# A change to a kernel

A Trainium2 kernel in raw Bass. Each change is traced through the code before it is run; then its result is given, and at the end why.

## The inputs

From the reference program:

~~~python
kernel_name = 'mk_early_fusion_d1_tok_img1024_r4_02913f'
~~~

The reference program's inputs, by name, type and shape:

~~~text
x: float32 [8, 256, 256, 3]
txt: float32 [8, 128, 256]
L0_tok_ccm: float32 [3, 3]
L0_tok_ccm_bias: float32 [3]
L0_tok_shifts: float32 [3, 16]
L0_tok_slopes: float32 [3, 16]
L0_tok_conv_w: float32 [3, 1]
L0_tok_conv_b: float32 [1]
L0_attn_W_DKV: float32 [256, 64]
L0_attn_W_UK: float32 [64, 256]
L0_attn_W_UV: float32 [64, 256]
L0_attn_W_UQ: float32 [256, 256]
L0_attn_W_O: float32 [256, 256]
L0_ffn_router_w: float32 [256, 8]
L0_ffn_w1: float32 [8, 256, 1024]
L0_ffn_w2: float32 [8, 1024, 256]
L0_ffn_bias: float32 [1, 1, 256]
~~~

## The kernel

This version passes the check below. Parts that the changes do not touch are left out, as marked.

~~~python
from contextlib import ExitStack
import numpy as np
import concourse.bass as bass
from concourse import mybir
F32 = mybir.dt.float32
F32R = mybir.dt.float32r
BF16 = mybir.dt.bfloat16
I32 = mybir.dt.int32
U32 = mybir.dt.uint32
ALU = mybir.AluOpType
ACT = mybir.ActivationFunctionType
AX_X = mybir.AxisListType.X
P = 128
B = 8
NT = 3
T = NT * P
DIM = 256
KC = DIM // P
LAT = 64
HEADS = 16
HD = DIM // HEADS
HALF = HEADS // 2
CH = 3
PTS = 16
E = 8
TOPK = 2
FFN = 1024
FC = FFN // P
TILES = B * NT
CAP = TILES * P // E
CT = CAP // P
SLOTS = TOPK * E * CAP
EPS = 1e-5
SCALE = 1.0 / np.sqrt(HD)
MASKED = -1.0e30
Q_PARTS = (0, 0, 0, 1, 1, 2)
K_PARTS = (0, 1, 2, 0, 1, 0)
MROW = len(Q_PARTS) * HD
MPARTS = 2
SROWS = MROW + MPARTS
GH = 4
# ... lines 42 to 48 stand in the diff
FAR = float(1 << 20)
NPRM = 9 + 3 + 48 + 48 + 3 + 1 + DIM
MAT_UK = KC * P + KC * DIM
MAT_WO = MAT_UK + 2 * DIM
NMAT = MAT_WO + KC * DIM + KC * E
def rows_to_all(ap, n):
    return bass.AP(tensor=ap.tensor, offset=ap.offset, ap=[[0, P], [1, n]])
def build(nc, x, txt, params, mats, w1, w2, out):
    slot_rows = nc.dram_tensor("slot_rows", [SLOTS, ROW], F32, kind="Internal").ap()
    with ExitStack() as ctx:
        def sb(name, shape, dt=F32, where=None):
            return (where or ctx).enter_context(nc.sbuf_tensor(name, shape, dt))
        banks = [ctx.enter_context(nc.psum_tensor(f"bank{i}", [P, 512], F32)) for i in range(2)]
        s_bank = ctx.enter_context(nc.psum_tensor("s_bank", [P, 3, 512], F32))
        t_bank = ctx.enter_context(nc.psum_tensor("t_bank", [P, 3, 512], F32))
        ident = sb("ident", [P, P])
        wr = [sb(f"wr{i}", [P, NW]) for i in range(2)]
        w_in = [ctx.enter_context(nc.semaphore(f"w_in{i}")) for i in range(2)]
        sent = [ctx.enter_context(nc.semaphore(f"sent{q}")) for q in range(2)]
        sent_last = ctx.enter_context(nc.semaphore("sent_last"))
        res_out = ctx.enter_context(nc.semaphore("res_out"))
        common = (ident, banks, s_bank, t_bank, sb)
        routed = (sent, sent_last, res_out)
        front(nc, common, wr, w_in, routed, x, txt, params, mats, w1, w2, slot_rows, out)
        experts(nc, common, wr, w_in, routed, w1, w2, slot_rows, out)
def front(nc, common, wr, w_in, routed, x, txt, params, mats, w1, w2, slot_rows, out):
    ident, banks, s_bank, t_bank, sb = common
    sent, sent_last, res_out = routed
    IT = NT - 1
    W = DIM
    KE = TOPK * E
    NG = 2
    FIRST, LAST = -1, 2 * B + 4
    def live(b):
        return 0 <= b < B
    def turn_live(n):
        return 0 <= n < 2 * B
    def late(b):
        return 2 <= b < B
    with ExitStack() as own:
        def buf(name, shape, dt=F32):
            return sb(name, shape, dt, own)
        def sem(name):
            return own.enter_context(nc.semaphore(name))
        hid = buf("hid", [P, B, NT, DIM])
# ... lines 94 to 100 left out
        flag_i = buf("flag_i", [1, 1], I32)
        prm = buf("prm", [P, NPRM])
        bias = prm[:, NPRM - DIM:NPRM]
        ccm_t = prm[:, 0:9]
        cbias = prm[:, 9:12]
        shift_t = prm[:, 12:60]
        slope_t = prm[:, 60:108]
        conv_t = prm[:, 108:111]
        convb_t = prm[:, 111:112]
        curve_w = buf("curve_w", [P, CH * PTS])
        minus_s = buf("minus_s", [P, CH])
        warm = buf("warm", [P, NT])
        less = buf("less", [P, MPARTS * HALF * T // P], BF16)
        mat = buf("mat", [P, NMAT])
        dkv = mat[:, 0:KC * P].rearrange("p (c n) -> p c n", c=KC)
        uq = mat[:, KC * P:KC * P + KC * DIM].rearrange("p (c n) -> p c n", c=KC)
        uk = mat[:, MAT_UK:MAT_UK + DIM]
        uv = mat[:, MAT_UK + DIM:MAT_WO]
        wo = mat[:, MAT_WO:MAT_WO + KC * DIM].rearrange("p (c n) -> p c n", c=KC)
        rw = mat[:, MAT_WO + KC * DIM:NMAT].rearrange("p (c e) -> p c e", c=KC)
        xin = [wr[q][:, 0:CH * IT * W].rearrange("p (c j w) -> p c j w", j=IT, c=CH) for q in range(2)]
        acc = wr[0][:, IT * W * CH:NW].rearrange("p (j w) -> p j w", j=IT)
        g = buf("g", [P, CH, IT, W])
        r = buf("r", [P, CH, IT, W])
        stats = buf("stats", [P, NT, 6])
        mv = buf("mv", [P, NT, 2])
        ve = buf("ve", [P, NT])
        rstd = buf("rstd", [P, NT])
        xn = buf("xn", [P, NT, DIM])
        xnT = buf("xnT", [P, KC, T])
        ckvT = buf("ckvT", [P, T])
        part = [[buf(f"part{k}{i}", [P, T], BF16) for i in range(3)] for k in range(4)]
        qs = [[buf(f"qs{q}{h}", [SROWS, HALF, T], BF16) for h in range(2)] for q in range(2)]
        ks = [[buf(f"ks{q}{h}", [SROWS, HALF, T], BF16) for h in range(2)] for q in range(2)]
        vb = [buf(f"vb{q}", [P, NT, HEADS, 32]) for q in range(2)]
        mx = buf("mx", [P, NG, NT, GH])
        ms = buf("ms", [P, NG, NT, MPARTS, GH], BF16)
        mT = buf("mT", [MPARTS * GH, NG, T], BF16)
        pt = buf("pt", [P, 4, 2, 2 * T])
        cx = buf("cx", [P, NG, T])
        rs = buf("rs", [P, NG, NT, GH])
        cxn = [buf(f"cxn{q}", [P, NT, P]) for q in range(2)]
        cn = buf("cn", [P, KC, T])
        tri = buf("tri", [P, P], BF16)
        ones = buf("ones", [P, P], BF16)
        iota_i = buf("iota_i", [P, TOPK, E], I32)
# ... lines 147 to 154 stand in the diff
        rstd2 = buf("rstd2", [P, NT])
        row = [buf(f"row{q}", [P, NT, ROW]) for q in range(2)]
        rowT = buf("rowT", [P, KC, T])
        logits = buf("logits", [P, NT, E])
        top = buf("top", [P, NT, 8])
        top_i = buf("top_i", [P, NT, 8], U32)
        top_f = buf("top_f", [P, NT, TOPK])
        shifted = buf("shifted", [P, NT, E])
        expd = buf("expd", [P, NT, E])
        ssum = buf("ssum", [P, NT])
        rsum = buf("rsum", [P, NT])
        etop = buf("etop", [P, NT, TOPK])
        oh = buf("oh", [P, NT, TOPK, E])
        ohb = buf("ohb", [P, NT, KE], BF16)
        seen = buf("seen", [P, NT + 1, KE], BF16)
        pick = buf("pick", [P, NT, TOPK, E])
        ranked = buf("ranked", [P, NT, TOPK, E])
        rank = buf("rank", [P, NT, TOPK])
        first = buf("first", [P, NT, TOPK])
        full = buf("full", [P, NT, TOPK])
        slot_f = buf("slot_f", [P, NT, TOPK])
        slot_i = [buf(f"slot_i{q}", [P, NT, TOPK], I32) for q in range(2)]
        consts = sem("consts")
        masks = sem("masks")
        ones_made = sem("ones_made")
        minus_made = sem("minus_made")
        minus_in = sem("minus_in")
        curve_made = sem("curve_made")
        warm_made = sem("warm_made")
        stack_soft = sem("stack_soft")
        routes_ready = sem("routes_ready")
        prm_in = sem("prm_in")
        mats_in = sem("mats_in")
        rest_in = sem("rest_in")
        text_in = [sem(f"text_in{i}") for i in range(2)]
        x_in = [sem(f"x_in{q}") for q in range(2)]
        empty_made = sem("empty_made")
        zeroed = sem("zeroed")
        prepared = sem("prepared")
        shifts_made = sem("shifts_made")
        g_base = sem("g_base")
        g_step = sem("g_step")
        relu_done = sem("relu_done")
        acc_step = sem("acc_step")
        more_step = sem("more_step")
# ... lines 200 to 255 left out
        PIECES = 4
        def logit_bank(b):
            return C[:, T:T + NT * E] if b < B - 2 else s_bank[:, 0, 0:NT * E]
        def rank_bank(b):
            return C[:, T:T + NT * KE] if b < B - 2 else s_bank[:, 1, 0:NT * KE]
        def project_bank(b, k):
            return s_bank[:, 2, :] if b == B - 1 and k else M[0]
        def rows_bank(b, c):
            return M[1] if b == B - 1 and c else M[0]
        EARLY = 2
        EARLY_ORDER = (((0, 0), (1, 0), (2, 0), (0, 1), (1, 1), (3, 0), (0, 2), (1, 2), (2, 1), (3, 1), (2, 2), (3, 2)),
                       tuple((k, i) for half in ((0, 1), (2, 3)) for i in range(3) for k in half))
        EARLY_BANKS = (("s0", "s1", "s2", "t0"), (1, "C", 1, "C"))
        def bank_of(key):
            if key == "C":
                return C
            return M[key] if key in (0, 1) else (s_bank if key[0] == "s" else t_bank)[:, int(key[1]), :]
        def qk_step(b, k, stage):
            return 12 * b + (EARLY_ORDER[b].index((k, stage)) if b < EARLY else 3 * k + stage) + 1
        def part_made(b, k, stage):
            if b == 0:
                mine = [(kk, i) for kk, i in EARLY_ORDER[0] if kk % 2 == k % 2]
                return (part_dve if k % 2 else part_sb), mine.index((k, stage)) + 1
            return part_sb, qk_step(b, k, stage) - 6
        def part_key(b, k):
            return EARLY_BANKS[b][k] if b < EARLY else 1
        def stack_count(b, half):
            return 16 * (NL * (b + 1) - (len(K_PARTS) if half == 0 else 0))
        def stack(queue, b, k, stage, landed=None):
            half, s = k // 2, k % 2
            dst = (ks if s else qs)[b % 2][half]
            queue.wait_ge(*part_made(b, k, stage))
            if b >= 2 and stage == 0:
                queue.wait_ge(t_ready, 12 * (2 * (b - 2) + half + 1))
            for at, piece in enumerate(K_PARTS if s else Q_PARTS):
                if piece == stage:
                    queue.dma_start(dst[at:MROW:len(Q_PARTS)], part[k][stage][:, :]).then_inc(landed or stack_in[half], 16)
        block = own.enter_context(nc.Block())
        @block.sync
        def _(sp):
            def load_x(b):
                if b >= 2:
                    sp.wait_ge(g_step, 6 * (b - 2) + 6)
                sp.dma_start(xin[b % 2].rearrange("p c j w -> p (c j w)"), x[b]).then_inc(x_in[b % 2], 16)
# ... lines 300 to 310 stand in the diff
                else:
                    sp.wait_ge(res_last, 1)
                sp.dma_start(out[b * T:(b + 1) * T, :].rearrange("(t p) d -> p t d", p=P),
                             hid[:, b, :, :]).then_inc(res_out, 16)
            load_x(0)
            sp.wait_ge(x_in[0], 16)
            sp.dma_start(mat[:, 0:MAT_WO], mats[:, 0:MAT_WO]).then_inc(mats_in, 16)
            load_x(1)
            sp.dma_start(mat[:, MAT_WO:NMAT], mats[:, MAT_WO:NMAT]).then_inc(rest_in, 16)
            sp.dma_start(hid[:, 1:B, NT - 1, :], txt[1:B].rearrange("b p d -> p b d")).then_inc(text_in[1], 16)
            load_x(2)
            for i in range(3):
                stack(sp, 0, 0, i)
            for i in range(3):
                for k in (2, 3):
                    stack(sp, 0, k, i)
            for n in range(FIRST, LAST):
                b = n // 2
                if n % 2 == 0:
                    if b + 1 == 1:
                        for i in range(3):
                            for k in (2, 3):
                                stack(sp, 1, k, i)
                    elif live(b + 1):
                        for i in range(3):
                            stack(sp, b + 1, 3, i)
                    if live(b + 2) and live(b + 4):
                        load_x(b + 4)
                    if live(b - 2):
                        store(b - 2)
                    if b + 2 == B:
                        sp.wait_ge(tok_done, B)
                        for i, w in enumerate(weight_layouts(w1, w2, 0)):
                            sp.dma_start(wr[i][:, :].rearrange("p (c f) -> p c f", f=w.shape[2]),
                                         w).then_inc(w_in[i], 16)
                else:
                    if b + 2 == 1:
                        for i in range(3):
                            for k in (0, 1):
                                stack(sp, 1, k, i)
                        load_x(3)
                    elif live(b + 2):
                        for k in range(3):
                            for i in range(3):
                                stack(sp, b + 2, k, i)
                if 0 <= n < PIECES:
                    empty_rows(n)
            for i in range(2):
                sp.wait_ge(w_in[i], 16)
            sp.wait_ge(zeroed, 16 * (PIECES + 1))
        @block.gpsimd
        def _(pool):
            pool.memset(ident[:, :], 0.0).then_inc(consts, 1)
            pool.memset(eps_t[:, :], EPS).then_inc(consts, 1)
            pool.memset(neg_half[:, :], -0.5).then_inc(consts, 1)
            pool.wait_ge(consts, 3)
            pool.affine_select(out=ident[:, :], in_=ident[:, :], compare_op=ALU.not_equal, fill=1.0, base=0,
                               pattern=[[-1, P]], channel_multiplier=1).then_inc(consts, 1)
            pool.wait_ge(consts, 4)
            pool.tensor_copy(ident_b[:, :], ident[:, :]).then_inc(consts, 1)
            pool.memset(less[:, :], -1.0).then_inc(minus_made, 1)
            pool.memset(minus_b[:, :], 0.0).then_inc(masks, 1)
            pool.memset(mask_q[:, :], 0.0).then_inc(masks, 1)
            pool.memset(mask_k[:, :], 0.0).then_inc(masks, 1)
            pool.wait_ge(masks, 3)
            pool.affine_select(out=minus_b[:, :], in_=minus_b[:, :], compare_op=ALU.not_equal, fill=-1.0, base=0,
                               pattern=[[-1, P]], channel_multiplier=1).then_inc(masks, 1)
            pool.affine_select(out=mask_q[:, :], in_=mask_q[:, :], compare_op=ALU.is_ge, fill=MASKED, base=0,
                               pattern=[[-1, P]], channel_multiplier=1).then_inc(masks, 1)
            pool.affine_select(out=mask_k[:, :], in_=mask_k[:, :], compare_op=ALU.is_ge, fill=MASKED, base=0,
                               pattern=[[1, P]], channel_multiplier=-1).then_inc(masks, 1)
            pool.wait_ge(prm_in, 16)
            pool.tensor_scalar(minus_s[:, :], shift_t.rearrange("p (c n) -> p c n", c=CH)[:, :, 0], -1.0, None,
                               ALU.mult).then_inc(shifts_made, 1)
            for c in range(CH):
# ... lines 386 to 394 stand in the diff
            pool.wait_ge(ones_made, 2)
            def rstds(b):
                pool.wait_ge(var_done, NT * b + NT)
                pool.tensor_tensor(ve[:, :], mv[:, :, 1], eps_t[:, :], ALU.add).then_inc(ve_done, 1)
                pool.wait_ge(ve_done, b + 1)
                pool.tensor_tensor(rstd[:, :], ve[:, :], neg_half[:, :], ALU.pow).then_inc(rstd_done, 1)
            def rstds2(b):
                pool.wait_ge(var2_done, NT * b + NT)
                pool.tensor_tensor(ve2[:, :], mv2[:, :, 1], eps_t[:, :], ALU.add).then_inc(ve2_done, 1)
                pool.wait_ge(ve2_done, b + 1)
                pool.tensor_tensor(rstd2[:, :], ve2[:, :], neg_half[:, :], ALU.pow).then_inc(rstd2_done, 1)
            def residual(b):
                pool.wait_ge(row_done, (NT + 1) * b + NT + 1)
                pool.tensor_tensor(hid[:, b, :, :], hid[:, b, :, :],
                                   bias.rearrange("p (o d) -> p o d", o=1).to_broadcast([P, NT, DIM]),
                                   ALU.add).then_inc(res_done, 1)
            def send(b, i):
                q, (k, t) = b % 2, divmod(i, NT)
                pool.indirect_dma_start(
                    out=slot_rows, out_offset=bass.IndirectOffsetOnAxis(ap=slot_i[q][:, t, k:k + 1], axis=0),
                    in_=row[q][:, t, :], in_offset=None, bounds_check=SLOTS - 1,
                    oob_is_err=False).then_inc(sent_last if b == B - 1 and k else sent[q], 16)
            def paced(n, p):
                if turn_live(n):
                    pool.wait_ge(exp_done, 3 * (4 * n + p) + 1)
            rstds(0)
            pool.memset(tri[:, :], 1.0).then_inc(routes_ready, 1)
            pool.memset(ones[:, :], 1.0).then_inc(routes_ready, 1)
            pool.memset(seen[:, :, :], 0.0).then_inc(routes_ready, 1)
            pool.iota(iota_i[:, :, :], pattern=[[0, TOPK], [1, E]], base=0,
                      channel_multiplier=0).then_inc(routes_ready, 1)
            pool.iota(base_i[:, :, :], pattern=[[E * CAP, TOPK], [CAP, E]], base=0,
                      channel_multiplier=0).then_inc(routes_ready, 1)
            for q in range(2):
                pool.memset(row[q][:, :, DIM + 1 + TOPK:ROW], 0.0).then_inc(routes_ready, 1)
            pool.wait_ge(routes_ready, 7)
            pool.affine_select(out=tri[:, :], in_=tri[:, :], compare_op=ALU.is_gt, fill=0.0, base=0,
                               pattern=[[1, P]], channel_multiplier=-1).then_inc(routes_ready, 1)
            pool.tensor_copy(iota_e[:, :, :], iota_i[:, :, :]).then_inc(routes_ready, 1)
            pool.tensor_copy(base[:, :, :], base_i[:, :, :]).then_inc(routes_ready, 1)
            for i in range(3):
                stack(pool, 0, 1, i, stack_soft)
            rstds(1)
            for n in range(FIRST, LAST):
                b = n // 2
# ... lines 440 to 450 left out
                else:
                    if live(b - 1):
                        rstds2(b - 1)
                    if b == 2:
                        pool.wait_ge(zeroed, 16 * (PIECES + 1))
# ... lines 456 to 471 left out
        def _(pe):
# ... lines 473 to 558 left out
            def project(b, k):
# ... lines 560 to 562 left out
                for at, t in enumerate((0, 1) if k == 0 else (2,)):
                    for c in range(KC):
                        mm = pe.matmul(dst[:, at * DIM:(at + 1) * DIM], cn[:, c, t * P:(t + 1) * P], wo[:, c, :],
# ... lines 566 to 598 left out
            def token_values(b, i, bank):
                take(bank, v_sb, 2 * b + i + 1)
                for at, t in enumerate((0, 1) if i == 0 else (2,)):
                    mm = pe.matmul(M[bank][:, at * DIM:(at + 1) * DIM], ckvT[:, t * P:(t + 1) * P], uv[:, :],
# ... lines 603 to 612 left out
            def router(b):
# ... lines 614 to 616 left out
                for t in range(NT):
                    for c in range(KC):
                        mm = pe.matmul(dst[:, t * E:(t + 1) * E], rowT[:, c, t * P:(t + 1) * P], rw[:, c, :],
# ... lines 620 to 751 left out
        def _(act):
# ... lines 753 to 821 left out
            def token_values(b, i, bank):
# ... lines 823 to 825 left out
                tiles = slice(0, 2) if i == 0 else slice(2, 3)
                src = M[bank][:, 0:(2 - i) * DIM].rearrange("p (t h d) -> p t h d", h=HEADS, d=HD)
                act.activation(vb[b % 2][:, tiles, :, 0:HD], src, ACT.Copy).then_inc(v_sb, 1)
# ... lines 829 to 930 left out
        def _(dve):
# ... lines 932 to 957 left out
            def normalise(n, grp):
# ... lines 959 to 963 left out
                by = rs[:, grp, :, :].rearrange("p j (h o) -> p j h o", o=1).to_broadcast([P, NT, GH, HD])
                dve.tensor_tensor(dst, src, by, ALU.mult).then_inc(cxn_done, 1)
            def residual(b, k):
                dve.wait_ge(wo_ps, 2 * b + k + 1)
                tiles = slice(0, 2) if k == 0 else slice(2, 3)
                src = project_bank(b, k)[:, 0:(2 - k) * DIM].rearrange("p (t d) -> p t d", d=DIM)
                dve.tensor_tensor(hid[:, b, tiles, :], hid[:, b, tiles, :], src, ALU.add).then_inc(hid_add, 1)
            def colours(b, i):
# ... lines 972 to 976 left out
                dve.scalar_tensor_tensor(out=g[:, d, :, :], in0=xin[b % 2][:, c, :, :],
                                         scalar=ccm_t[:, c * CH + d:c * CH + d + 1], in1=g[:, d, :, :],
                                         op0=ALU.mult, op1=ALU.add).then_inc(g_step, 1)
            def curve(b, channels=range(CH)):
                for c in channels:
                    dve.wait_ge(relu_done, CH * b + c + 1)
                    if c == 0:
                        dve.tensor_scalar(acc, r[:, 0, :, :], curve_w[:, 0:1], convb_t[:, 0:1],
                                          ALU.mult, ALU.add).then_inc(acc_step, 1)
                    else:
                        dve.wait_ge(acc_step, CH * b + c)
                        dve.scalar_tensor_tensor(out=acc, in0=r[:, c, :, :],
                                                 scalar=curve_w[:, c * PTS:c * PTS + 1], in1=acc,
                                                 op0=ALU.mult, op1=ALU.add).then_inc(acc_step, 1)
            def curve_rest(b):
                dve.wait_ge(acc_step, CH * b + CH)
                dve.sem_inc(passed, 1)
                with dve.If(more_points):
                    with dve.Fori(1, PTS) as i:
# ... lines 996 to 999 left out
                        for c in range(CH):
                            dve.wait_ge(more_step, done + CH + c)
                            dve.scalar_tensor_tensor(out=acc, in0=r[:, c, :, :],
                                                     scalar=curve_w[:, bass.ds(c * PTS + i, 1)], in1=acc,
                                                     op0=ALU.mult, op1=ALU.add).then_inc(more_step, 1)
# ... lines 1005 to 1037 left out
            def scaled2(b):
# ... lines 1039 to 1042 left out
                for t in range(NT):
                    dve.tensor_scalar(row[q][:, t, 0:DIM], hid[:, b, t, :], mv2[:, t, 0:1], rstd2[:, t:t + 1],
                                      ALU.subtract, ALU.mult).then_inc(row_done, 1)
                dve.tensor_copy(row[q][:, :, DIM:DIM + 1].bitcast(I32),
                                token[:, NT * b:NT * b + NT].rearrange("p (t o) -> p t o", o=1)).then_inc(row_done, 1)
            def choose(b):
# ... lines 1049 to 1053 left out
                dve.tensor_tensor(shifted[:, :, :], logits[:, :, :], top[:, :, 0:1].to_broadcast([P, NT, E]),
# ... lines 1055 to 1063 left out
            def mark(b):
                dve.wait_ge(step, steps[0])
                then(dve.tensor_copy(top_f[:, :, :], top_i[:, :, 0:TOPK]))
                for c in range(TOPK):
                    then(dve.tensor_tensor(oh[:, :, c, :], iota_e[:, 0:1, :].to_broadcast([P, NT, E]),
                                           top_f[:, :, c:c + 1].to_broadcast([P, NT, E]), ALU.is_equal), c == 1)
                then(dve.tensor_copy(ohb[:, :, :], oh[:, :, :, :].rearrange("p t k e -> p t (k e)")))
                for t in range(NT):
                    ins = dve.tensor_tensor(seen[:, t + 1, :], seen[:, t, :], ohb[:, t, :], ALU.add)
# ... lines 1073 to 1076 left out
            def weigh(b):
                q = b % 2
                dve.wait_ge(gate_exp, b + 1)
                then(dve.tensor_reduce(ssum[:, :], expd[:, :, :], AX_X, ALU.add), False)
# ... lines 1081 to 1083 left out
                then(dve.tensor_reduce(etop[:, :, :], pick[:, :, :, :], AX_X, ALU.add))
                then(dve.tensor_tensor(row[q][:, :, DIM + 1:DIM + 1 + TOPK], etop[:, :, :],
                                       rsum[:, :].rearrange("p (t o) -> p t o", o=1).to_broadcast([P, NT, TOPK]),
                                       ALU.mult), False)
                for t in range(NT):
                    then(dve.tensor_tensor(pick[:, t, :, :], base[:, :, :], oh[:, t, :, :], ALU.mult), t == NT - 1)
                then(dve.tensor_reduce(first[:, :, :], pick[:, :, :, :], AX_X, ALU.add), False)
                dve.wait_ge(rank_ps, b + 1)
                then(dve.tensor_copy(seen[:, 0, :], seen[:, NT, :]), False)
            def place(b):
                q = b % 2
                then(dve.tensor_reduce(rank[:, :, :], ranked[:, :, :, :], AX_X, ALU.add))
                then(dve.tensor_scalar(full[:, :, :], rank[:, :, :], float(CAP), FAR, ALU.is_ge, ALU.mult), False)
                then(dve.tensor_tensor(slot_f[:, :, :], rank[:, :, :], first[:, :, :], ALU.add))
                then(dve.tensor_tensor(slot_f[:, :, :], slot_f[:, :, :], full[:, :, :], ALU.add))
# ... lines 1099 to 1108 left out
            def last_residual(b):
                dve.wait_ge(row_done, (NT + 1) * b + NT + 1)
                dve.tensor_tensor(hid[:, b, :, :], hid[:, b, :, :],
                                  bias.rearrange("p (o d) -> p o d", o=1).to_broadcast([P, NT, DIM]),
                                  ALU.add).then_inc(res_last, 1)
# ... lines 1114 to 1208 left out
def s_region(bank, j, i):
    w = (j + 1) * P
    if j == 2:
        return bank[:, i, 0:w], w
    if j == 1:
        return bank[:, 2, i * w:(i + 1) * w], w
    return bank[:, i, T:T + P], w
def pair_region(bank, j):
    w = (j + 1) * P
    if j == 2:
        return bank[:, 0:2, 0:w]
    if j == 1:
        return bank[:, 2, :].rearrange("p (i c) -> p i c", i=2)
    return bank[:, 0:2, T:T + P]
def weight_layouts(w1, w2, e):
    return w1[e].rearrange("(c p) f -> p c f", p=P), w2[e].rearrange("(c p) d -> p c d", p=P)
def experts(nc, common, wr, w_in, routed, w1, w2, slot_rows, out):
    ident, banks, s_bank, t_bank, sb = common
    sent, sent_last, res_out = routed
    U = TOPK * E
    NX = 4
    with ExitStack() as own:
        def buf(name, shape, dt=F32):
            return sb(name, shape, dt, own)
        def sem(name):
            return own.enter_context(nc.semaphore(name))
        wh = [[buf(f"wh{i}{q}", [P, NW], F32R) for q in range(2)] for i in range(2)]
        wl = [[buf(f"wl{i}{q}", [P, NW], F32R) for q in range(2)] for i in range(2)]
        xr = [buf(f"xr{i}", [P, CT, ROW]) for i in range(NX)]
        xh = [buf(f"xh{k}", [P, KC, CAP], F32R) for k in range(TOPK)]
        xl = [buf(f"xl{k}", [P, KC, CAP], F32R) for k in range(TOPK)]
        h = [buf(f"h{i}", [P, CAP]) for i in range(2)]
        hh = buf("hh", [P, FC, CAP], F32R)
        hl = buf("hl", [P, FC, CAP], F32R)
        yo = [buf(f"yo{k}", [P, CT, DIM]) for k in range(TOPK)]
        w_split = [sem(f"w_split{i}") for i in range(2)]
        w_first = [sem(f"w_first{i}") for i in range(2)]
        x_in = [sem(f"e_x_in{i}") for i in range(NX)]
        x_ps = sem("x_ps")
        xh_done = sem("xh_done")
        xl_done = sem("xl_done")
        w_high = [sem(f"w_high{i}") for i in range(2)]
        h_ps = sem("h_ps")
        gelu_done = sem("gelu_done")
# ... lines 1253 to 1259 stand in the diff
        y_banks = [banks[0][:, 0:DIM], banks[1][:, 0:DIM], s_bank[:, KC, 0:DIM]]
        ROWS_AT = 4
        PIECE = 256
        PIECES = [slice(at, at + PIECE) for at in range(0, NW, PIECE)]
        def steps(u):
            return FC * u
        def last_in_bank(u, f):
            if f >= NH:
                return steps(u) + f - NH
            return steps(u - 1) + max(g for g in range(FC) if g % NH == f % NH)
        block = own.enter_context(nc.Block())
        def rows_of(dram, u):
            return dram.rearrange("(s t p) d -> s p t d", t=CT, p=P)[(u % TOPK) * E + u // TOPK]
        @block.sync
        def _(sp):
            def load_rows(u):
                sp.dma_start(xr[u % NX][:, :, :], rows_of(slot_rows, u)).then_inc(x_in[u % NX], 16)
            def load_weights(e, i):
                w = weight_layouts(w1, w2, e)[i]
                sp.wait_ge(w_split[i], 2 * e)
                sp.dma_start(wr[i][:, :].rearrange("p (c f) -> p c f", f=w.shape[2]), w).then_inc(w_in[i], 16)
            sp.wait_ge(sent[0], 16 * (B // 2) * NT * TOPK)
            sp.wait_ge(sent[1], 16 * ((B // 2) * NT * TOPK - NT))
            load_rows(0)
            sp.wait_ge(sent_last, 16 * NT)
            for u in range(1, NX):
                load_rows(u)
            for i in range(2):
                load_weights(1, i)
            for u in range(U):
                i, e = u % 2, u // 2 + 2
# ... lines 1291 to 1297 stand in the diff
            def split(e, i):
                q = e % 2
                pool.wait_ge(w_in[i], 16 * (e + 1))
                if e >= 2:
                    if i == 0:
                        pool.wait_ge(h_ps, steps(TOPK * (e - 1)))
                    else:
                        pool.wait_ge(y_ps, CT * TOPK * (e - 1))
                for cols in PIECES:
                    pool.tensor_copy(wh[i][q][:, cols], wr[i][:, cols]).then_inc(w_high[i], 1)
                pool.wait_ge(w_high[i], len(PIECES) * e)
                for cols in PIECES:
                    m = pool.tensor_tensor(wl[i][q][:, cols], wr[i][:, cols], wh[i][q][:, cols].bitcast(F32),
# ... lines 1311 to 1327 stand in the diff
            split(1, 0)
            split(1, 1)
            for u in range(U):
                if u:
                    add_rows(u - 1)
                e = (u + 3) // 2
# ... lines 1334 to 1340 stand in the diff
                act.wait_ge(x_ps, u + 1)
                if u >= 2:
                    act.wait_ge(h_ps, steps(u - 1))
                act.activation(xh[u % TOPK][:, :, :], x_banks, ACT.Copy).then_inc(xh_done, 1)
            def hidden(u, f):
                at = steps(u) + f
                act.wait_ge(h_ps, at + 1)
                act.activation(hh[:, f, :], h_banks[f % NH], ACT.Gelu_apprx_tanh)
                if at >= 2:
                    act.wait_ge(hl_done, at - 1)
                act.activation(h[f % 2][:, :], h_banks[f % NH], ACT.Gelu_apprx_tanh).then_inc(gelu_done, 1)
# ... lines 1352 to 1358 stand in the diff
                                   scale=xr[u % NX][:, t, DIM + 1 + k:DIM + 2 + k]).then_inc(y_sb, 1)
            def first_high(i):
                act.wait_ge(w_in[i], 16)
                for half in range(2):
                    cols = slice(half * NW // 2, (half + 1) * NW // 2)
                    act.activation(wh[i][0][:, cols], wr[i][:, cols], ACT.Copy).then_inc(w_first[i], 1)
            first_high(0)
            rows(0)
            first_high(1)
            rows(1)
            for f in range(FC):
                hidden(0, f)
            for u in range(U):
                for f in range(FC):
                    if u + 1 < U and f < FC - 1:
                        hidden(u + 1, f)
                    if u + 2 < U and f == ROWS_AT:
                        rows(u + 2)
                results(u)
                if u + 1 < U:
                    hidden(u + 1, FC - 1)
        @block.vector
        def _(dve):
            def rows(u):
                dve.wait_ge(xh_done, u + 1)
                dve.tensor_tensor(xl[u % TOPK][:, :, :], x_banks, xh[u % TOPK][:, :, :].bitcast(F32),
                                  ALU.subtract).then_inc(xl_done, 1)
            def hidden(u, f):
                at = steps(u) + f
                dve.wait_ge(gelu_done, at + 1)
                dve.tensor_tensor(hl[:, f, :], h[f % 2][:, :], hh[:, f, :].bitcast(F32),
                                  ALU.subtract).then_inc(hl_done, 1)
            for half in range(2):
                cols = slice(half * NW // 2, (half + 1) * NW // 2)
                dve.wait_ge(w_first[0], half + 1)
                dve.tensor_tensor(wl[0][0][:, cols], wr[0][:, cols], wh[0][0][:, cols].bitcast(F32),
                                  ALU.subtract).then_inc(w_split[0], 1)
            rows(0)
            rows(1)
            for f in range(FC):
                hidden(0, f)
            for u in range(U):
                for f in range(FC):
                    if u + 1 < U:
                        hidden(u + 1, f)
                    if u + 2 < U and f == ROWS_AT:
                        rows(u + 2)
        @block.tensor
        def _(pe):
            def transpose_rows(u):
                rows = xr[u % NX]
                pe.wait_ge(x_in[u % NX], 16 * (u // NX + 1))
                if u:
                    pe.wait_ge(xl_done, u)
                for t in range(CT):
                    for c in range(KC):
                        m = pe.transpose(s_bank[:, c, t * P:(t + 1) * P], rows[:, t, c * P:(c + 1) * P], ident[:, :])
                m.then_inc(x_ps, 1)
            def hidden(u, f):
                q, k = (u // TOPK) % 2, u % TOPK
                w1h, w1l = (w[0][q][:, :].rearrange("p (c f) -> p c f", c=KC) for w in (wh, wl))
                cols = slice(f * P, (f + 1) * P)
                if f == 0:
                    pe.wait_ge(xl_done, u + 1)
                    pe.wait_ge(w_split[0], 2 * (u // TOPK) + 2)
                if last_in_bank(u, f) >= 0:
                    pe.wait_ge(gelu_done, last_in_bank(u, f) + 1)
                parts = [(w, xx, c) for c in range(KC) for w, xx in ((w1h, xh[k]), (w1h, xl[k]), (w1l, xh[k]))]
                for i, (w, xx, c) in enumerate(parts):
# ... lines 1428 to 1440 stand in the diff
                    for i, (hx, w) in enumerate(((hh, w2h), (hh, w2l), (hl, w2h))):
                        m = pe.matmul(y_banks[t], hx[:, f, rows], w[:, f, :], start=(f == 0 and i == 0),
                                      stop=(f == FC - 1 and i == 2))
                    if f == FC - 1:
                        m.then_inc(y_ps, 1)
            transpose_rows(0)
# ... lines 1447 to 1459 stand in the diff
        a = np.asarray(a)
        rows = KC * P
        wide = np.zeros((rows, cols or a.shape[1]), a.dtype)
        wide[:a.shape[0], :a.shape[1]] = a
        return wide.reshape(KC, P, -1).transpose(1, 0, 2).reshape(P, -1)
    def of(name):
        return np.asarray(inputs[f"L0_{name}"])
    x = np.asarray(inputs["x"]).reshape(B, NT - 1, P, DIM, CH).transpose(0, 2, 4, 1, 3).reshape(B, P, -1)
    params = np.concatenate([of(f"tok_{n}").ravel() for n in _TOK] + [of("ffn_bias").ravel()])
    def by_depth(a):
        return a.reshape(-1, 2, HALF, HD).transpose(0, 1, 3, 2).reshape(-1, DIM)
    up = np.zeros((P, 2 * DIM), x.dtype)
    up[:LAT] = np.concatenate([by_depth(of("attn_W_UK")), of("attn_W_UV")], axis=1)
    mats = np.concatenate([by_rows(of("attn_W_DKV"), P), by_rows(by_depth(of("attn_W_UQ"))), up, by_rows(of("attn_W_O")),
                           by_rows(of("ffn_router_w"))], axis=1)
    return {"x": x, "txt": inputs["txt"], "params": params, "mats": mats, "w1": of("ffn_w1"), "w2": of("ffn_w2")}
def kernel(**inputs):
    import concourse.bacc as _bacc
    from concourse.bass_utils import run_bass_kernel_spmd as _run
    nc = _bacc.Bacc("TRN2", target_bir_lowering=False, num_devices=1)
    arrays, args = {}, []
    for name, data in laid_out(inputs).items():
        a = np.ascontiguousarray(data)
        arrays[f"in_{name}"] = a
        args.append(nc.dram_tensor(f"in_{name}", a.shape, mybir.dt.from_np(a.dtype), kind="ExternalInput").ap())
    out = nc.dram_tensor("out", (OUT_ROWS, DIM), F32, kind="ExternalOutput").ap()
    build(nc, *args, out)
    return _run(nc, [arrays], core_ids=[0]).results[0]["out"][:TOKENS].reshape(B, T, DIM)
~~~

## The check

Each version is built for the chip and then run in the instruction-level simulator with its race detector on. The run must end, and the outputs must be finite and agree with the reference within bounds. A version can fail by a data race, a semaphore race, a deadlock, NaN or inf, wrong values, a read of memory that it has not written, or a refusal by the build. The simulator fills memory that was never written with NaN and refuses most reads of bytes that still belong to an earlier tile.

## Change 1, to the kernel above

~~~diff
--- before.py
+++ after.py
@@ -42,7 +42,7 @@
 BANK_TILES = ((0, 2), (1,))
 NW = KC * FFN
 TOKENS = B * T
-OUT_ROWS = TOKENS + P
+OUT_ROWS = TOKENS + TOPK * P
 ROW = DIM + 4
 ROUTER_STEPS = 29
 RANK_STEP = 14
@@ -147,8 +147,8 @@
         base_i = buf("base_i", [P, TOPK, E], I32)
         iota_e = buf("iota_e", [P, TOPK, E])
         base = buf("base", [P, TOPK, E])
-        token = buf("token", [P, TILES + 1], I32)
-        empty = buf("empty", [P, 1, ROW])
+        token = buf("token", [P, TILES + TOPK], I32)
+        empty = buf("empty", [P, TOPK, ROW])
         stats2 = buf("stats2", [P, NT, 6])
         mv2 = buf("mv2", [P, NT, 2])
         ve2 = buf("ve2", [P, NT])
@@ -300,11 +300,12 @@
             def empty_rows(i):
                 if i == 0:
                     sp.wait_ge(empty_made, 3)
-                    sp.dma_start(out[TOKENS:OUT_ROWS, :], empty[:, 0, 0:DIM]).then_inc(zeroed, 16)
-                share = SLOTS // P // PIECES
+                    sp.dma_start(out[TOKENS:OUT_ROWS, :].rearrange("(k p) d -> p k d", p=P),
+                                 empty[:, :, 0:DIM]).then_inc(zeroed, 16)
+                share, k = SLOTS // P // PIECES, i * TOPK // PIECES
                 flat = slot_rows.rearrange("(a p) d -> p a d", p=P)
                 sp.dma_start(flat[:, i * share:(i + 1) * share, :],
-                             empty[:, :, :].to_broadcast([P, share, ROW])).then_inc(zeroed, 16)
+                             empty[:, k:k + 1, :].to_broadcast([P, share, ROW])).then_inc(zeroed, 16)
             def store(b):
                 if b < B - 1:
                     sp.wait_ge(res_done, b + 1)
@@ -386,9 +387,9 @@
                 pool.tensor_scalar(curve_w[:, c * PTS:(c + 1) * PTS], slope_t[:, c * PTS:(c + 1) * PTS],
                                    conv_t[:, c:c + 1], None, ALU.mult).then_inc(curve_made, 1)
             pool.memset(empty[:, :, :], 0.0).then_inc(empty_made, 1)
-            pool.iota(token[:, :], pattern=[[P, TILES + 1]], base=0, channel_multiplier=1).then_inc(empty_made, 1)
+            pool.iota(token[:, :], pattern=[[P, TILES + TOPK]], base=0, channel_multiplier=1).then_inc(empty_made, 1)
             pool.wait_ge(empty_made, 2)
-            pool.tensor_copy(empty[:, 0, DIM:DIM + 1].bitcast(I32), token[:, TILES:TILES + 1]).then_inc(empty_made, 1)
+            pool.tensor_copy(empty[:, :, DIM].bitcast(I32), token[:, TILES:TILES + TOPK]).then_inc(empty_made, 1)
             pool.wait_ge(empty_made, 3)
             for q in range(2):
                 pool.memset(vb[q][:, :, :, HD:2 * HD], 1.0).then_inc(ones_made, 1)
@@ -1253,7 +1254,7 @@
         hl_done = sem("hl_done")
         y_ps = sem("y_ps")
         y_sb = sem("y_sb")
-        added = sem("added")
+        added = [sem(f"added{k}") for k in range(TOPK)]
         h_banks = [t_bank[:, 0, 0:CAP], t_bank[:, 1, 0:CAP], t_bank[:, 2, 0:CAP]]
         NH = len(h_banks)
         x_banks = s_bank[:, 0:KC, 0:CAP]
@@ -1291,7 +1292,7 @@
                 if e < E:
                     load_weights(e, i)
                 if u + NX < U:
-                    sp.wait_ge(added, 16 * CT * (u + 1))
+                    sp.wait_ge(added[u % TOPK], 16 * CT * (u // TOPK + 1))
                     load_rows(u + NX)
         @block.gpsimd
         def _(pool):
@@ -1311,17 +1312,17 @@
                                            ALU.subtract)
                 m.then_inc(w_split[i], 2)
             def add_rows(u):
-                pool.wait_ge(y_sb, CT * (u + 1))
-                if u:
-                    pool.wait_ge(added, 16 * CT * u)
-                else:
+                for k in range(TOPK if u >= TOPK else 0):
+                    pool.wait_ge(added[k], 16 * CT * (u // TOPK))
+                if u == 0:
                     pool.wait_ge(res_out, 16 * B)
                 for t in range(CT):
+                    pool.wait_ge(y_sb, CT * u + t + 1)
                     pool.indirect_dma_start(
                         out=out, out_offset=bass.IndirectOffsetOnAxis(
                             ap=xr[u % NX][:, t, DIM:DIM + 1].bitcast(I32), axis=0),
                         in_=yo[u % TOPK][:, t, :], in_offset=None, bounds_check=OUT_ROWS - 1,
-                        compute_op=ALU.add).then_inc(added, 16)
+                        compute_op=ALU.add).then_inc(added[u % TOPK], 16)
             pool.wait_ge(w_first[1], 2)
             pool.tensor_tensor(wl[1][0][:, :], wr[1][:, :], wh[1][0][:, :].bitcast(F32),
                                ALU.subtract).then_inc(w_split[1], 2)
@@ -1334,7 +1335,8 @@
                 if u and e < E:
                     split(e, 1 - u % 2)
             add_rows(U - 1)
-            pool.wait_ge(added, 16 * CT * U)
+            for k in range(TOPK):
+                pool.wait_ge(added[k], 16 * CT * E)
         @block.scalar
         def _(act):
             def rows(u):
@@ -1352,7 +1354,7 @@
             def results(u):
                 k = u % TOPK
                 if u >= TOPK:
-                    act.wait_ge(added, 16 * CT * (u - 1))
+                    act.wait_ge(added[k], 16 * CT * (u // TOPK))
                 for t in range(CT):
                     act.wait_ge(y_ps, CT * u + t + 1)
                     act.activation(yo[k][:, t, :], y_banks[t], ACT.Copy,
@@ -1428,13 +1430,13 @@
                     m = pe.matmul(h_banks[f % NH], w[:, c, cols], xx[:, c, :], start=(i == 0),
                                   stop=(i == len(parts) - 1))
                 m.then_inc(h_ps, 1)
-            def result(u, f):
+            def result(u, f, tiles=range(CT)):
                 q = (u // TOPK) % 2
                 w2h, w2l = (w[1][q][:, :].rearrange("p (c d) -> p c d", c=FC) for w in (wh, wl))
                 if f == 0:
                     pe.wait_ge(w_split[1], 2 * (u // TOPK) + 2)
                 pe.wait_ge(hl_done, steps(u) + f + 1)
-                for t in range(CT):
+                for t in tiles:
                     rows = slice(t * P, (t + 1) * P)
                     if f == 0 and u:
                         pe.wait_ge(y_sb, CT * (u - 1) + t + 1)
@@ -1447,13 +1449,15 @@
             transpose_rows(1)
             for f in range(FC):
                 hidden(0, f)
-            for u in range(U):
+            for u in range(U - 1):
                 for f in range(FC):
                     result(u, f)
-                    if u + 1 < U:
-                        hidden(u + 1, f)
+                    hidden(u + 1, f)
                     if u + 2 < U and f == ROWS_AT:
                         transpose_rows(u + 2)
+            for t in range(CT):
+                for f in range(FC):
+                    result(U - 1, f, (t,))
 _TOK = ("ccm", "ccm_bias", "shifts", "slopes", "conv_w", "conv_b")
 def laid_out(inputs):
     def by_rows(a, cols=None):
~~~

### Trace

1. The diff, hunk by hunk.
- `OUT_ROWS` grows from TOKENS+128 to TOKENS+256.
- `token` becomes [P, 26] and `empty` becomes [P, 2, 260].
- `empty_rows` writes two blocks of spare output rows and picks `empty[:, k:k+1, :]` per piece.
- The `iota` and the index copy into `empty` widen to two columns.
- `added` becomes two semaphores, one per k.
- The SP wait before `load_rows(u + NX)` uses `added[u % TOPK]`.
- `add_rows` changes its waits, takes `y_sb` per tile, and increments `added[u % TOPK]`.
- The closing Pool wait covers both semaphores.
- ACT `results` waits on `added[k]`.
- PE `result` gains `tiles`; the last u runs tile by tile.

2. Constants. TILES = 24, T = 384, TOKENS = 3072, CAP = 384, CT = 3, SLOTS = 6144, U = 16, E = 8. OUT_ROWS is 3328, so `bounds_check=OUT_ROWS - 1` is 3327. The iota gives `token[p, 24]` = 3072+p and `token[p, 25]` = 3200+p, so the largest index is 3327. It is in bounds.

3. Is the index copy legal? `empty[:, :, DIM].bitcast(I32)` is [P, 2] with a step of 260 elements, and the source `token[:, TILES:TILES + TOPK]` is [P, 2]. Both are 4-byte types, so the bitcast changes no size, and the partition stays in dim 0. Both operands are in SBUF, which GpSimd may use. `pool.wait_ge(empty_made, 2)` orders the memset and iota before it, and the counts 1, 2, 3 are unchanged. The small integers survive the copy.

4. Do the pieces match the k halves of `slot_rows`? There are 6144/128 = 48 blocks and share = 12. k = i*2//4 gives 0, 0, 1, 1. Pieces 0 and 1 cover blocks 0–23, which are slots 0–3071, the E*CAP = 3072 slots of choice 0. Pieces 2 and 3 cover choice 1. This agrees with `rows_of`, whose index `(u % TOPK) * E + u // TOPK` puts k outermost. The output write views 256 rows as (k p), so [P, 2, 256] on both sides, and its source columns 0:DIM are zeros. `zeroed` still gets five increments of 16, matching `16 * (PIECES + 1)`.

5. Space. `empty` grows by 1040 bytes and `token` by 4. The printed front buffers come to roughly 190,000 bytes per partition, against about 208 KiB usable; some declarations are left out. The growth is small. One added semaphore lies in the experts' scope.

6. Which adds can now overlap? `add_rows(u)` waits, for u >= 2, on `added[0]` and `added[1]` >= 48*(u//2).
- u=0: `res_out` at 128, no `added` wait.
- u=1: no `added` wait, so it may overlap u=0. Pool has already passed the `res_out` wait.
- u=2: both at 48, so u=0 and u=1 have landed.
- u=3: the same 48s, so it may overlap u=2 only.
- u=8, 9: both at 192, meaning u=0..7 have landed.
- u=15: both at 336, so it overlaps u=14 only.

7. Do u=2e and u=2e+1 touch one output row? The Trainium skill's DMA page warns that an accumulate reads its destination and writes later, and that a write landing between is lost. Units 2e and 2e+1 are expert e as first and as second choice. A token's two choices are different experts, the two leading entries of `top_i`, so no real token sits in both. Empty slots go to 3072+p for k=0 and to 3200+p for k=1, so the spare rows are disjoint too. A token with second choice e and first choice e+1 lies in u=2e+1 and u=2e+2, and the even unit's wait on `added[1]` orders those.

8. What about the three tiles inside one unit? Real tokens occur once per k. Two mostly empty tiles could name the same spare row. Their gate column is zero from `empty`, so each addend is zero. Those rows are also cut off by `[:TOKENS]`. The new `y_sb` waits lie between these DMAs but add no concurrency to the set.

9. Can `added[k]` be met by the wrong increments? Unit u adds 3*16 = 48. Unit u+2, the next user of that semaphore, is issued only after Pool has seen 48*(u//2+1). A full multiple therefore means all three DMAs of u, as the skill's rule on two DMAs sharing a semaphore demands. At the end each reaches 48*8 = 384 = 16*CT*E.

10. Buffer reuse. SP at u=0 waits for `added[0]` >= 48 before filling `xr[0]` with u=4; at u=1, for `added[1]` >= 48; at u=11, for `added[1]` >= 288, which is unit 11 itself. The adds read the index column and follow `y_sb`, which follows ACT's scale read, so that chain covers every reader of `xr`. ACT `results(2)` waits for `added[0]` >= 48, so `yo[0]` has been read; `results(15)` waits for `added[1]` >= 336, unit 13. Each is exactly the previous user of that `yo`.

11. Per-tile `y_sb`. Pool waits for 3u+t+1 before sending tile t. ACT increments once per tile in order, and its queue is strict FIFO, so `yo[k][:, t, :]` is complete.

12. Last unit on PE. For t=0, f runs 0..7; `hl_done` reaches 128 at f=7, after all of `hidden(15, f)` was issued in the u=14 loop. Each t has f=0 with `y_sb` >= 42+t+1, so its bank has been drained, and start is set there. `y_ps` increments at f=7 per t, giving 46, 47, 48, which ACT awaits in that order. No later hidden step overwrites `hh` or `hl`. While ACT reads bank t, PE writes t+1, and the three targets lie in `banks[0]`, `banks[1]` and the third bank of `s_bank`, so no bank is shared.

13. Deadlock? For even u >= 2 `add_rows` still needs everything up to u-1; for odd u it needs less than before. ACT's wait for u needs only unit u-2, whose `y_sb` is already issued. Neither hangs on a later item. PE's last loop waits only on earlier work.

14. Weighing. The riskiest access is the overlap of the adds of units 2e and 2e+1 into `out`. It is closed by distinct experts per token, the second set of spare rows, and `pool.wait_ge(added[k], 16 * CT * (u // TOPK))`. Residual doubt lies in the strided bitcast and in how the race detector sees indirect adds. The forecast is a pass.

Verdict before the run: it passes the check (chance of passing: 90 in 100).

### Result

The version passed the check. It also gave the right result on a Trainium2 chip.

## Why change 1 passed

A near version failed with a data race:

~~~text
RaceCondition: Single-core race (core 0)
READ(out) without proper synchronization with prior op WRITE(out) that updates added0 to 240, but this READ only waited on added0 >= 192. Both are SDMA packets (numbered per (queue, engine) ring, over the whole run, in the order their producers registered them): prior is packet #80 on SWDGE queue 0 (qPoolDynamic) engine 10; current is packet #83 on SWDGE queue 0 (qPoolDynamic) engine 10: same ring (engine 10), but no packet from #80 up to (not including) #83 carries DMB, and a bit on the later packet itself orders nothing before it. Remedy: DMB on the earlier packet (or one between them) if th [cut]
[cut]
~~~

From that version to this one:

~~~diff
--- before.py
+++ after.py
@@ -43,5 +43,5 @@
 NW = KC * FFN
 TOKENS = B * T
-OUT_ROWS = TOKENS + P
+OUT_ROWS = TOKENS + TOPK * P
 ROW = DIM + 4
 ROUTER_STEPS = 29
@@ -148,6 +148,6 @@
         iota_e = buf("iota_e", [P, TOPK, E])
         base = buf("base", [P, TOPK, E])
-        token = buf("token", [P, TILES + 1], I32)
-        empty = buf("empty", [P, 1, ROW])
+        token = buf("token", [P, TILES + TOPK], I32)
+        empty = buf("empty", [P, TOPK, ROW])
         stats2 = buf("stats2", [P, NT, 6])
         mv2 = buf("mv2", [P, NT, 2])
@@ -301,9 +301,10 @@
                 if i == 0:
                     sp.wait_ge(empty_made, 3)
-                    sp.dma_start(out[TOKENS:OUT_ROWS, :], empty[:, 0, 0:DIM]).then_inc(zeroed, 16)
-                share = SLOTS // P // PIECES
+                    sp.dma_start(out[TOKENS:OUT_ROWS, :].rearrange("(k p) d -> p k d", p=P),
+                                 empty[:, :, 0:DIM]).then_inc(zeroed, 16)
+                share, k = SLOTS // P // PIECES, i * TOPK // PIECES
                 flat = slot_rows.rearrange("(a p) d -> p a d", p=P)
                 sp.dma_start(flat[:, i * share:(i + 1) * share, :],
-                             empty[:, :, :].to_broadcast([P, share, ROW])).then_inc(zeroed, 16)
+                             empty[:, k:k + 1, :].to_broadcast([P, share, ROW])).then_inc(zeroed, 16)
             def store(b):
                 if b < B - 1:
@@ -387,7 +388,7 @@
                                    conv_t[:, c:c + 1], None, ALU.mult).then_inc(curve_made, 1)
             pool.memset(empty[:, :, :], 0.0).then_inc(empty_made, 1)
-            pool.iota(token[:, :], pattern=[[P, TILES + 1]], base=0, channel_multiplier=1).then_inc(empty_made, 1)
+            pool.iota(token[:, :], pattern=[[P, TILES + TOPK]], base=0, channel_multiplier=1).then_inc(empty_made, 1)
             pool.wait_ge(empty_made, 2)
-            pool.tensor_copy(empty[:, 0, DIM:DIM + 1].bitcast(I32), token[:, TILES:TILES + 1]).then_inc(empty_made, 1)
+            pool.tensor_copy(empty[:, :, DIM].bitcast(I32), token[:, TILES:TILES + TOPK]).then_inc(empty_made, 1)
             pool.wait_ge(empty_made, 3)
             for q in range(2):
~~~

The riskiest step is letting the adds of units 2e and 2e+1 into `out` overlap. `for k in range(TOPK if u >= TOPK else 0)` makes unit u wait only for `48*(u//2)` on each semaphore, so an odd unit does not wait for the even unit before it.

Real tokens are safe there, since the two choices of one token are different experts. Unused slots are the danger. The near version gave both choices the one spare block, `token[:, TILES:TILES + 1]`, so an unused slot at partition p named row 3072+p for either choice.

Its message fits. The prior write brings `added0` to 240 = 48*5, the last tile of unit 8; the read waited for 192, the wait of units 8 and 9. A read after unit 8's last tile is therefore likely unit 9's. The message adds that no DMB separates the packets, though they share a ring.

The only lines that differ give choice 1 its own block. `empty[:, k:k + 1, :]`, with k = 0, 0, 1, 1, fills choice 0 with 3072+p and choice 1 with 3200+p, so the overlapping units share no row.

The rule comes from the message and from the Trainium skill's DMA page: an accumulate reads its destination and writes it later, and the awaited semaphore orders it.

The trace in hindsight. The forecast was right. Steps 6 and 7 decided it: unit 9 may overlap unit 8 at 192, and distinct experts plus disjoint spare rows part them. Step 8 gives a reason that would not satisfy the checker: zero addends and rows cut off by `[:TOKENS]` also describe the near version's spare rows, and it was still failed. Two tiles of one unit would share a spare row if an expert's count for one choice fell below 256; that the drawn inputs avoid this is likely. Step 5's total and step 7's distinct indices rest partly on left-out lines. The pass settles the doubts about the strided bitcast and the detector's view of these adds on these inputs; the chip run gave the right result separately.

To carry over. When waits between accumulating indirect DMAs are loosened, list every destination row the newly overlapping DMAs can name, including the dummy rows of unused slots, because zero addends into discarded rows still count as a race for the checker.
